# Row-number hand-over to the gathers moved to the Vector engine, and the field products rescheduled around the interactions

A Trainium2 kernel in raw Bass, reviewed for correctness before it was run.

## The reference

~~~python
import numpy as np
import jax
import jax.numpy as jnp
def _softmax(x, axis=-1):
    return jax.nn.softmax(x, axis=axis)
def _gelu(x):
    return jax.nn.gelu(x, approximate=True)
def _silu(x):
    return jax.nn.silu(x)
def _sigmoid(x):
    return jax.nn.sigmoid(x)
def _layernorm(x, axis=-1, eps=1e-05):
    m = jnp.mean(x, axis=axis, keepdims=True)
    v = jnp.var(x, axis=axis, keepdims=True)
    return (x - m) / jnp.sqrt(v + eps)
def _scatter_add(tgt, idx, src, axis=0):
    return tgt.at[idx].add(src)
def _segment_sum(src, seg, n):
    return jax.ops.segment_sum(src, seg, n)
kernel_name = 'mk_rec_standalone_d1_rec_r8_21c91a'
def setup_inputs(seed: int=0):
    np.random.seed(seed)
    _w = jnp.asarray
    def _rec_inputs():
        import jax
        import jax.numpy as jnp
        _rk = jax.random.key(seed)
        r_dense = -0.00338568 + 1.0005 * jax.random.normal(jax.random.fold_in(_rk, 1), (512, 13), jnp.float32)
        r_sparse_idx = jnp.stack([jax.random.randint(jax.random.fold_in(jax.random.fold_in(_rk, 2), 0), (512,), 2, 12500, jnp.int32), jax.random.randint(jax.random.fold_in(jax.random.fold_in(_rk, 2), 1), (512,), 1, 99999, jnp.int32), jax.random.randint(jax.random.fold_in(jax.random.fold_in(_rk, 2), 2), (512,), 0, 12500, jnp.int32), jax.random.randint(jax.random.fold_in(jax.random.fold_in(_rk, 2), 3), (512,), 5, 12500, jnp.int32), jax.random.randint(jax.random.fold_in(jax.random.fold_in(_rk, 2), 4), (512,), 20, 99993, jnp.int32), jax.random.randint(jax.random.fold_in(jax.random.fold_in(_rk, 2), 5), (512,), 0, 99993, jnp.int32), jax.random.randint(jax.random.fold_in(jax.random.fold_in(_rk, 2), 6), (512,), 2, 99999, jnp.int32), jax.random.randint(jax.random.fold_in(jax.random.fold_in(_rk, 2), 7), (512,), 2, 99995, jnp.int32), jax.random.randint(jax.random.fold_in(jax.random.fold_in(_rk, 2), 8), (512,), 0, 99999, jnp.int32), jax.random.randint(jax.random.fold_in(jax.random.fold_in(_rk, 2), 9), (512,), 2, 99986, jnp.int32), jax.random.randint(jax.random.fold_in(jax.random.fold_in(_rk, 2), 10), (512,), 4, 99999, jnp.int32), jax.random.randint(jax.random.fold_in(jax.random.fold_in(_rk, 2), 11), (512,), 15, 99999, jnp.int32), jax.random.randint(jax.random.fold_in(jax.random.fold_in(_rk, 2), 12), (512,), 0, 99989, jnp.int32), jax.random.randint(jax.random.fold_in(jax.random.fold_in(_rk, 2), 13), (512,), 5, 99990, jnp.int32), jax.random.randint(jax.random.fold_in(jax.random.fold_in(_rk, 2), 14), (512,), 2, 99996, jnp.int32), jax.random.randint(jax.random.fold_in(jax.random.fold_in(_rk, 2), 15), (512,), 3, 99994, jnp.int32), jax.random.randint(jax.random.fold_in(jax.random.fold_in(_rk, 2), 16), (512,), 0, 99998, jnp.int32), jax.random.randint(jax.random.fold_in(jax.random.fold_in(_rk, 2), 17), (512,), 13, 99998, jnp.int32), jax.random.randint(jax.random.fold_in(jax.random.fold_in(_rk, 2), 18), (512,), 10, 12498, jnp.int32), jax.random.randint(jax.random.fold_in(jax.random.fold_in(_rk, 2), 19), (512,), 0, 99999, jnp.int32), jax.random.randint(jax.random.fold_in(jax.random.fold_in(_rk, 2), 20), (512,), 0, 99995, jnp.int32), jax.random.randint(jax.random.fold_in(jax.random.fold_in(_rk, 2), 21), (512,), 1, 99998, jnp.int32), jax.random.randint(jax.random.fold_in(jax.random.fold_in(_rk, 2), 22), (512,), 1, 99997, jnp.int32), jax.random.randint(jax.random.fold_in(jax.random.fold_in(_rk, 2), 23), (512,), 2, 99989, jnp.int32), jax.random.randint(jax.random.fold_in(jax.random.fold_in(_rk, 2), 24), (512,), 6, 12500, jnp.int32), jax.random.randint(jax.random.fold_in(jax.random.fold_in(_rk, 2), 25), (512,), 2, 99995, jnp.int32)], axis=1)
        return (r_dense, r_sparse_idx)
    r_dense, r_sparse_idx = _rec_inputs()
    def _L0_rec_setup():
        import jax, jax.numpy as jnp
        import numpy as np
        B, NF, D, V, NDENSE = (2048, 26, 64, 12500, 13)
        key = jax.random.key(seed)
        ks = jax.random.split(key, 16)
        s = 0.05
        return {'dense': jax.random.normal(ks[0], (B, NDENSE), jnp.float32), 'sparse_idx': jax.random.randint(ks[1], (B, NF), 0, V), 'emb_tables': jax.random.normal(ks[2], (NF, V, D), jnp.float32) * s, 'dw1': jax.random.normal(ks[3], (NDENSE, D), jnp.float32) * s, 'db1': jnp.zeros((D,), jnp.float32), 'dw2': jax.random.normal(ks[4], (D, D), jnp.float32) * s, 'db2': jnp.zeros((D,), jnp.float32), 'ow1': jax.random.normal(ks[5], ((NF + 1) * D + NF * (NF + 1) // 2, 512), jnp.float32) * s, 'ob1': jnp.zeros((512,), jnp.float32), 'ow2': jax.random.normal(ks[6], (512, 256), jnp.float32) * s, 'ob2': jnp.zeros((256,), jnp.float32), 'ow3': jax.random.normal(ks[7], (256, 128), jnp.float32) * s, 'ob3': jnp.zeros((128,), jnp.float32), 'ow4': jax.random.normal(ks[8], (128, 1), jnp.float32) * s, 'ob4': jnp.zeros((1,), jnp.float32)}
    _L0_rec_all = _L0_rec_setup()
    _L0_rec_in = {k: v for k, v in _L0_rec_all.items() if k in ('emb_tables', 'dw1', 'db1', 'dw2', 'db2', 'ow1', 'ob1', 'ow2', 'ob2', 'ow3', 'ob3', 'ow4', 'ob4')}
    del _L0_rec_all
    return {'r_dense': r_dense, 'r_sparse_idx': r_sparse_idx, 'L0_rec_emb_tables': _L0_rec_in['emb_tables'], 'L0_rec_dw1': _L0_rec_in['dw1'], 'L0_rec_db1': _L0_rec_in['db1'], 'L0_rec_dw2': _L0_rec_in['dw2'], 'L0_rec_db2': _L0_rec_in['db2'], 'L0_rec_ow1': _L0_rec_in['ow1'], 'L0_rec_ob1': _L0_rec_in['ob1'], 'L0_rec_ow2': _L0_rec_in['ow2'], 'L0_rec_ob2': _L0_rec_in['ob2'], 'L0_rec_ow3': _L0_rec_in['ow3'], 'L0_rec_ob3': _L0_rec_in['ob3'], 'L0_rec_ow4': _L0_rec_in['ow4'], 'L0_rec_ob4': _L0_rec_in['ob4']}
def reference(r_dense, r_sparse_idx, L0_rec_emb_tables, L0_rec_dw1, L0_rec_db1, L0_rec_dw2, L0_rec_db2, L0_rec_ow1, L0_rec_ob1, L0_rec_ow2, L0_rec_ob2, L0_rec_ow3, L0_rec_ob3, L0_rec_ow4, L0_rec_ob4):
    import jax
    import jax.numpy as jnp
    def _L0_rec_ref(dense, sparse_idx, emb_tables, dw1, db1, dw2, db2, ow1, ob1, ow2, ob2, ow3, ob3, ow4, ob4):
        import jax, jax.numpy as jnp
        import numpy as np
        B, NF, D, V, NDENSE = (2048, 26, 64, 12500, 13)
        h = jax.nn.relu(dense @ dw1 + db1)
        dense_emb = jax.nn.relu(h @ dw2 + db2)
        f_ids = jnp.arange(emb_tables.shape[0])[None, :]
        sparse_emb = emb_tables[f_ids, sparse_idx]
        emb = jnp.concatenate([dense_emb[:, None, :], sparse_emb], axis=1)
        inter = jnp.einsum('bfd,bgd->bfg', emb, emb)
        iu0, iu1 = jnp.triu_indices(emb.shape[1], k=1)
        pairs = inter[:, iu0, iu1]
        z = jnp.concatenate([emb.reshape(emb.shape[0], -1), pairs], axis=1)
        z = jax.nn.relu(z @ ow1 + ob1)
        z = jax.nn.relu(z @ ow2 + ob2)
        z = jax.nn.relu(z @ ow3 + ob3)
        return z @ ow4 + ob4
    y = _L0_rec_ref(r_dense, r_sparse_idx, L0_rec_emb_tables, L0_rec_dw1, L0_rec_db1, L0_rec_dw2, L0_rec_db2, L0_rec_ow1, L0_rec_ob1, L0_rec_ow2, L0_rec_ob2, L0_rec_ow3, L0_rec_ob3, L0_rec_ow4, L0_rec_ob4)
    return y
_drawn_inputs = setup_inputs
def setup_inputs(seed=0):
    import zlib
    import numpy as np
    out = dict(_drawn_inputs(seed))
    spreads = {'L0_rec_db1': (0.0, 0.1),
     'L0_rec_db2': (0.0, 0.1),
     'L0_rec_ob1': (0.0, 0.1),
     'L0_rec_ob2': (0.0, 0.1),
     'L0_rec_ob3': (0.0, 0.1)}
    factors = {}
    for name, (base, spread) in spreads.items():
        noise = np.random.default_rng([zlib.crc32(name.encode()), seed]).standard_normal(out[name].shape)
        drawn = base * np.exp(spread * noise) if base else spread * noise
        out[name] = jnp.asarray(drawn.astype(out[name].dtype))
    for name, factor in factors.items():
        out[name] = (out[name] * factor).astype(out[name].dtype)
    return out
~~~

## The kernel before

This version passed the check below.

~~~python
from contextlib import ExitStack
import concourse.bass as bass
from concourse import mybir
B = 512
NF = 26
V = 12500
D = 64
ND = 13
NE = NF + 1
H1, H2, H3 = 512, 256, 128
P = 128
TILES = B // P
FIELD_CHUNKS = NF // 2
QUAD = 32
SLOTS = 7
QUAD_SLOTS = [6, 6, 7, 7]
PLACES = 4 * SLOTS
DENSE_PLACE = SLOTS - 1
IDLE_PLACE = 2 * SLOTS - 1
SPARSE_PLACES = [SLOTS * q + s for q in range(4) for s in range(QUAD_SLOTS[q])]
ONES_ROW = PLACES
CHUNKS = FIELD_CHUNKS + SLOTS
W_FIRST = 4
W_GROUP = 2
W_GROUPS = CHUNKS // W_GROUP
W_RING = 5
FREE_AT = {0: 4, 8: 8, 16: 12, 24: 13}
HALF = P // 2
GRPS = HALF // 4
AHEAD = 5
LAG = 5
FIRST, LAST = 0, TILES - 1
DENSE_X, DENSE_W1, DENSE_W2, DENSE_B1, DENSE_B2 = 0, B, B + D, B + 2 * D, B + 2 * D + 1
DENSE_COLS = B + 2 * D + 2
IDENT, OW2, OW3 = 0, P, P + 4 * H2
OW4 = OW3 + 2 * H3
OB2, OB3, OB4 = OW4 + 1, OW4 + 3, OW4 + 4
SMALL_COLS = OW4 + 5
F32 = mybir.dt.float32
F32R = mybir.dt.float32r
I32 = mybir.dt.int32
ACT = mybir.ActivationFunctionType
ALU = mybir.AluOpType
def build(nc, idx, tables, dense_pack, small_pack, w1, out):
    with ExitStack() as ctx:
        def sb(name, shape, dt=F32):
            return ctx.enter_context(nc.sbuf_tensor(name, shape, dt))
        def ps(name, shape):
            return ctx.enter_context(nc.psum_tensor(name, shape, F32))
        def sem(name):
            return ctx.enter_context(nc.semaphore(name))
        idx_raw = sb("idx_raw", [P, TILES, NF], I32)
        idx_wrap = sb("idx_wrap", [P, TILES, NF], I32)
        idx_pos = sb("idx_pos", [P, TILES, NF], I32)
        idx_lim = sb("idx_lim", [P, TILES, NF], I32)
        table_base = sb("table_base", [P, TILES, NF], I32)
        rows = sb("rows", [P, TILES, NF], I32)
        tile_rows = sb("tile_rows", [P, 2, NF], I32)
        gathered = sb("gathered", [P, NF, D])
        dense_sb = sb("dense_sb", [D, DENSE_COLS])
        small = sb("small", [P, SMALL_COLS])
        dense_h = sb("dense_h", [D, B])
        dense_emb = sb("dense_emb", [D, B])
        w_raw = sb("w_raw", [P, W_RING, W_GROUP, H1])
        w_hi = sb("w_hi", [P, CHUNKS, H1], F32R)
        w_lo = sb("w_lo", [P, CHUNKS, H1], F32R)
        emb = sb("emb", [P, PLACES, P])
        x_hi = sb("x_hi", [P, FIELD_CHUNKS, P], F32R)
        x_lo = sb("x_lo", [P, FIELD_CHUNKS, P], F32R)
        pairs = sb("pairs", [P, SLOTS, P])
        p_hi = sb("p_hi", [P, SLOTS, P], F32R)
        p_lo = sb("p_lo", [P, SLOTS, P], F32R)
        z1 = sb("z1", [P, H1])
        z1t = sb("z1t", [P, H1 // P, P])
        z2t = sb("z2t", [P, H2 // P, P])
        z3t = sb("z3t", [P, P])
        y = sb("y", [1, B])
        ident = small[:, IDENT:IDENT + P]
        ow2 = small[:, OW2:OW2 + 4 * H2].rearrange("p (k n) -> p k n", k=4)
        ow3 = small[:, OW3:OW3 + 2 * H3].rearrange("p (k n) -> p k n", k=2)
        ow4 = small[:, OW4:OW4 + 1]
        turned = [ps(f"turned{i}", [P, 512]) for i in range(2)]
        acc = ps("acc", [P, H1])
        inter = [ps(f"inter{i}", [P, 512]) for i in range(2)]
        bank_a, bank_b = (ps(f"bank_{x}", [P, 512]) for x in "ab")
        dense_mm1, dense_mm2 = bank_a[0:D, :], bank_b[0:D, :]
        z1_turned = [bank_a[:, 0:2 * P], bank_b[:, 0:2 * P]]
        z2_ps = [bank_a[:, 0:P], bank_b[:, 0:P]]
        z3_ps = bank_a[:, 0:P]
        y_ps = bank_b[0:1, 0:P]
        idx_in = sem("idx_in")
        base_made = sem("base_made")
        idx_step = sem("idx_step")
        rows_ready = sem("rows_ready")
        rows_copied = sem("rows_copied")
        dense_in = sem("dense_in")
        small_in = sem("small_in")
        w_in = [sem(f"w_in{i}") for i in range(W_RING)]
        w_hi_done = sem("w_hi_done")
        w_lo_done = sem("w_lo_done")
        dense_mm = sem("dense_mm")
        dense_act = sem("dense_act")
        ones_set = sem("ones_set")
        chunk_in = [sem(f"chunk_in{c}") for c in range(FIELD_CHUNKS)]
        chunk_free = sem("chunk_free")
        hi_done = sem("hi_done")
        raw_done = sem("raw_done")
        pool_went_on = sem("pool_went_on")
        pe_went_on = sem("pe_went_on")
        lo_done = sem("lo_done")
        dense_placed = sem("dense_placed")
        inter_done = sem("inter_done")
        moved_act = sem("moved_act")
        moved_dve = sem("moved_dve")
        p_hi_done = sem("p_hi_done")
        p_lo_done = sem("p_lo_done")
        acc_done = sem("acc_done")
        z1_done = sem("z1_done")
        z1_turn = sem("z1_turn")
        z1t_done = sem("z1t_done")
        z2_mm = sem("z2_mm")
        z2_act = sem("z2_act")
        z2_dve = sem("z2_dve")
        z3_mm = sem("z3_mm")
        z3_act = sem("z3_act")
        y_mm = sem("y_mm")
        y_done = sem("y_done")
        y_out = sem("y_out")
        block = ctx.enter_context(nc.Block())
        SPLIT_SLOTS = [(0, 2), (2, 4), (4, SLOTS)]
        PARTS = len(SPLIT_SLOTS)
        def place(s):
            return SPARSE_PLACES[s]
        def move(copy, k, quads):
            for j in quads:
                for q in range(4):
                    top = QUAD_SLOTS[q]
                    src = inter[k][QUAD * j:QUAD * j + PLACES, 0:GRPS * PLACES] \
                        .rearrange("p (n g) -> p n g", g=PLACES)[:, :, SLOTS * q:SLOTS * q + top]
                    dst = pairs[QUAD * q:QUAD * q + PLACES, 0:top, HALF * k:HALF * (k + 1)] \
                        .rearrange("p s (n j) -> p n s j", j=4)[:, :, :, j]
                    last = copy(dst, src)
            return last
        @block.sync
        def _(sp):
            sp.dma_start(idx_raw[:], idx).then_inc(idx_in, 16)
            for g in range(W_GROUPS):
                if g >= W_RING:
                    sp.wait_ge(w_lo_done, g - W_RING + 1)
                sp.dma_start(w_raw[:, g % W_RING], w1[:, g * W_GROUP:(g + 1) * W_GROUP, :]) \
                  .then_inc(w_in[g % W_RING], 16)
            sp.wait_ge(y_done, TILES)
            sp.dma_start(out, y[:]).then_inc(y_out, 16)
            sp.wait_ge(y_out, 16)
        @block.gpsimd
        def _(pool):
            nc.gpsimd.iota(table_base[:], pattern=[[0, TILES], [V, NF]], base=0,
                           channel_multiplier=0).then_inc(base_made, 1)
            pool.wait_ge(rows_ready, 1)
            with pool.Fori(0, TILES // 2) as pair:
                for half in range(2):
                    t = pair * 2 + half
                    nc.gpsimd.tensor_copy(tile_rows[:, half, :], rows[:, bass.ds(t, 1), :]) \
                      .then_inc(rows_copied, 1)
                    pool.wait_ge(rows_copied, t + 1)
                    for s in range(NF):
                        c = s // 2
                        if s in FREE_AT:
                            pool.wait_ge(chunk_free, t * FIELD_CHUNKS + FREE_AT[s])
                            pool.sem_inc(pool_went_on, 1)
                        pool.indirect_dma_start(
                            out=gathered[:, s, :], out_offset=None, in_=tables,
                            in_offset=bass.IndirectOffsetOnAxis(ap=tile_rows[:, half, s:s + 1], axis=0),
                        ).then_inc(chunk_in[c], 16)
        @block.tensor
        def _(pe):
            pe.sem_inc(chunk_free, FIELD_CHUNKS)
            pe.wait_ge(dense_in, 16)
            nc.tensor.matmul(dense_mm1, dense_sb[0:ND, DENSE_W1:DENSE_W1 + D],
                             dense_sb[0:ND, DENSE_X:DENSE_X + B], start=True, stop=True).then_inc(dense_mm, 1)
            pe.wait_ge(dense_act, 1)
            nc.tensor.matmul(dense_mm2, dense_sb[:, DENSE_W2:DENSE_W2 + D],
                             dense_h[:], start=True, stop=True).then_inc(dense_mm, 1)
            pe.wait_ge(small_in, 16)
            def product(hi, lo, chunk, first=False, last=False):
                nc.tensor.matmul(acc[:], hi, w_hi[:, chunk, :], start=first, stop=False)
                nc.tensor.matmul(acc[:], hi, w_lo[:, chunk, :], start=False, stop=False)
                return nc.tensor.matmul(acc[:], lo, w_hi[:, chunk, :], start=False, stop=last)
            def turn(t, c):
                pe.wait_ge(chunk_in[c], t * 32 + 32)
                if c >= 2:
                    pe.wait_ge(raw_done, t * NF + 2 * (c - 1))
                nc.tensor.transpose(turned[c % 2][:, 0:P], gathered[:, 2 * c:2 * c + 2, :]
                                    .rearrange("p f d -> p (f d)"), ident).then_inc(chunk_free, 1)
            def field_product(t, c):
                if c % W_GROUP == 0:
                    pe.wait_ge(w_lo_done, c // W_GROUP + 1)
                pe.wait_ge(lo_done, t * FIELD_CHUNKS + c + 1)
                product(x_hi[:, c, :], x_lo[:, c, :], c, first=(c == 0))
            def interactions(t):
                pe.wait_ge(raw_done, (t + 1) * NF)
                pe.wait_ge(dense_placed, t + 1)
                pe.sem_inc(pe_went_on, 1)
                for b in range(P):
                    k, j, n = b // HALF, b % 4, b % HALF // 4
                    mm = nc.tensor.matmul(inter[k][QUAD * j:QUAD * j + PLACES, n * PLACES:(n + 1) * PLACES],
                                          emb[0:D, :, b], emb[0:D, :, b], start=True, stop=True)
                    if b % HALF == HALF - 1:
                        mm.then_inc(inter_done, 1)
                    if b % HALF == HALF//2 - 1:
                        field_product(t, FIELD_CHUNKS - LAG + k)
            def pair_product(t, part):
                pe.wait_ge(p_lo_done, t * PARTS + part + 1)
                pe.wait_ge(w_lo_done, W_GROUPS)
                for s in range(*SPLIT_SLOTS[part]):
                    mm = product(p_hi[:, s, :], p_lo[:, s, :], FIELD_CHUNKS + s, last=(s == SLOTS - 1))
                if part == PARTS - 1:
                    mm.then_inc(acc_done, 1)
            def z1_to_features(t):
                for k in range(H1 // P):
                    if k % 2 == 0:
                        pe.wait_ge(z1_done, t * 2 + k // 2 + 1)
                    mm = nc.tensor.transpose(z1_turned[k // 2][:, k % 2 * P:(k % 2 + 1) * P],
                                             z1[:, k * P:(k + 1) * P], ident)
                    if k % 2:
                        mm.then_inc(z1_turn, 1)
            def layer2(t):
                for m in range(H2 // P):
                    for k in range(H1 // P):
                        if m == 0 and k % 2 == 0:
                            pe.wait_ge(z1t_done, t * 2 + k // 2 + 1)
                        mm = nc.tensor.matmul(z2_ps[m], ow2[:, k, m * P:(m + 1) * P],
                                              z1t[:, k, :], start=(k == 0), stop=(k == H1 // P - 1))
                    mm.then_inc(z2_mm, 1)
            def layer3(t):
                pe.wait_ge(z2_act, t + 1)
                nc.tensor.matmul(z3_ps, ow3[:, 0, :], z2t[:, 0, :], start=True, stop=False)
                pe.wait_ge(z2_dve, t + 1)
                nc.tensor.matmul(z3_ps, ow3[:, 1, :], z2t[:, 1, :], start=False, stop=True) \
                  .then_inc(z3_mm, 1)
            def layer4(t):
                pe.wait_ge(z3_act, t + 1)
                nc.tensor.matmul(y_ps, ow4, z3t[:], start=True, stop=True).then_inc(y_mm, 1)
            for c in range(AHEAD):
                turn(0, c)
                if c >= LAG:
                    field_product(0, c - LAG)
            for c in range(AHEAD - LAG, AHEAD):
                field_product(0, c)
            with pe.Fori(0, LAST) as t:
                for c in range(AHEAD, FIELD_CHUNKS):
                    turn(t, c)
                    if AHEAD <= c - LAG:
                        field_product(t, c - LAG)
                interactions(t)
                for c in range(FIELD_CHUNKS - LAG+2, FIELD_CHUNKS):
                    field_product(t, c)
                turn(t + 1, 0)
                turn(t + 1, 1)
                pair_product(t, 0)
                turn(t + 1, 2)
                pair_product(t, 1)
                turn(t + 1, 3)
                pair_product(t, 2)
                z1_to_features(t)
                field_product(t + 1, 0)
                turn(t + 1, 4)
                field_product(t + 1, 1)
                layer2(t)
                field_product(t + 1, 2)
                layer3(t)
                field_product(t + 1, 3)
                layer4(t)
                field_product(t + 1, 4)
            for c in range(AHEAD, FIELD_CHUNKS):
                turn(LAST, c)
                if AHEAD <= c - LAG:
                    field_product(LAST, c - LAG)
            interactions(LAST)
            for c in range(FIELD_CHUNKS - LAG+2, FIELD_CHUNKS):
                field_product(LAST, c)
            for part in range(PARTS):
                pair_product(LAST, part)
            z1_to_features(LAST)
            layer2(LAST)
            layer3(LAST)
            layer4(LAST)
        @block.scalar
        def _(act):
            act.dma_start(dense_sb[:], dense_pack).then_inc(dense_in, 16)
            act.dma_start(small[:], small_pack).then_inc(small_in, 16)
            act.wait_ge(dense_mm, 1)
            nc.scalar.activation(dense_h[:], dense_mm1, ACT.Relu,
                                 bias=dense_sb[:, DENSE_B1:DENSE_B1 + 1]).then_inc(dense_act, 1)
            act.wait_ge(dense_mm, 2)
            nc.scalar.activation(dense_emb[:], dense_mm2, ACT.Relu,
                                 bias=dense_sb[:, DENSE_B2:DENSE_B2 + 1]).then_inc(dense_act, 1)
            def weights_hi(g):
                act.wait_ge(w_in[g % W_RING], 16 * (g // W_RING + 1))
                nc.scalar.activation(w_hi[:, g * W_GROUP:(g + 1) * W_GROUP, :], w_raw[:, g % W_RING],
                                     ACT.Copy).then_inc(w_hi_done, 1)
            for g in range(W_FIRST):
                weights_hi(g)
            act.wait_ge(small_in, 16)
            def raw(t, c):
                bank = turned[c % 2]
                act.wait_ge(chunk_free, t * FIELD_CHUNKS + FIELD_CHUNKS + c + 1)
                nc.scalar.activation(emb[:, place(2 * c), :], bank[:, 0:P], ACT.Copy).then_inc(raw_done, 1)
                nc.scalar.activation(emb[0:D, place(2 * c + 1), :], bank[D:P, 0:P], ACT.Copy) \
                  .then_inc(raw_done, 1)
            def moves(t):
                for k in range(2):
                    act.wait_ge(inter_done, t * 2 + k + 1)
                    move(lambda dst, src: nc.scalar.activation(dst, src, ACT.Copy), k, (0, 1)) \
                        .then_inc(moved_act, 1)
                act.wait_ge(moved_act, t * 2 + 2)
                act.wait_ge(moved_dve, t * 2 + 2)
            def pairs_hi(part):
                part = slice(*SPLIT_SLOTS[part])
                nc.scalar.activation(p_hi[:, part, :], pairs[:, part, :], ACT.Copy).then_inc(p_hi_done, 1)
            def z1_relu(t):
                act.wait_ge(acc_done, t + 1)
                for k in range(2):
                    half = slice(k * H1 // 2, (k + 1) * H1 // 2)
                    nc.scalar.activation(z1[:, half], acc[:, half], ACT.Relu).then_inc(z1_done, 1)
            def z2_z3_relu(t):
                act.wait_ge(z2_mm, t * 2 + 1)
                nc.scalar.activation(z2t[:, 0, :], z2_ps[0], ACT.Relu,
                                     bias=small[:, OB2:OB2 + 1]).then_inc(z2_act, 1)
                act.wait_ge(z3_mm, t + 1)
                nc.scalar.activation(z3t[:], z3_ps, ACT.Relu,
                                     bias=small[:, OB3:OB3 + 1]).then_inc(z3_act, 1)
            for c in range(AHEAD):
                raw(0, c)
            for g in range(W_FIRST, W_GROUPS):
                weights_hi(g)
            with act.Fori(0, LAST) as t:
                for c in range(AHEAD, FIELD_CHUNKS):
                    raw(t, c)
                moves(t)
                for part in range(PARTS):
                    pairs_hi(part)
                for c in range(3):
                    raw(t + 1, c)
                z1_relu(t)
                for c in range(3, AHEAD):
                    raw(t + 1, c)
                z2_z3_relu(t)
            for c in range(AHEAD, FIELD_CHUNKS):
                raw(LAST, c)
            moves(LAST)
            for part in range(PARTS):
                pairs_hi(part)
            z1_relu(LAST)
            z2_z3_relu(LAST)
        @block.vector
        def _(dve):
            dve.wait_ge(idx_in, 16)
            nc.vector.tensor_scalar(idx_wrap[:], idx_raw[:], 0, V, ALU.is_lt, ALU.mult).then_inc(idx_step, 1)
            dve.wait_ge(idx_step, 1)
            nc.vector.tensor_tensor(idx_pos[:], idx_raw[:], idx_wrap[:], ALU.add).then_inc(idx_step, 1)
            dve.wait_ge(idx_step, 2)
            nc.vector.tensor_scalar(idx_lim[:], idx_pos[:], 0, V - 1, ALU.max, ALU.min).then_inc(idx_step, 1)
            dve.wait_ge(idx_step, 3)
            dve.wait_ge(base_made, 1)
            nc.vector.tensor_tensor(rows[:], idx_lim[:], table_base[:], ALU.add).then_inc(rows_ready, 1)
            nc.vector.memset(pairs[:], 1.0).then_inc(ones_set, 1)
            nc.vector.memset(emb[:, IDLE_PLACE, :], 0.0).then_inc(ones_set, 1)
            def weights_lo(g):
                dve.wait_ge(w_hi_done, g + 1)
                part = slice(g * W_GROUP, (g + 1) * W_GROUP)
                nc.vector.tensor_tensor(w_lo[:, part, :], w_raw[:, g % W_RING], w_hi[:, part, :],
                                        ALU.subtract).then_inc(w_lo_done, 1)
            for g in range(W_FIRST):
                weights_lo(g)
            dve.wait_ge(dense_act, 2)
            dve.wait_ge(ones_set, 2)
            dve.wait_ge(small_in, 16)
            def dense_place(t):
                tile = bass.ds(t * P, P)
                if t is not FIRST:
                    dve.wait_ge(p_lo_done, t * PARTS)
                nc.vector.tensor_copy(emb[0:D, DENSE_PLACE, :], dense_emb[:, tile])
                nc.vector.tensor_copy(pairs[0:D, SLOTS - 1, :], dense_emb[:, tile]).then_inc(dense_placed, 1)
            def split(t, c):
                x = emb[:, place(2 * c), :]
                dve.wait_ge(raw_done, t * NF + 2 * c + 1)
                nc.vector.tensor_copy(x_hi[:, c, :], x).then_inc(hi_done, 1)
                dve.wait_ge(hi_done, t * FIELD_CHUNKS + c + 1)
                nc.vector.tensor_tensor(x_lo[:, c, :], x, x_hi[:, c, :], ALU.subtract).then_inc(lo_done, 1)
            def moves(t):
                for k in range(2):
                    dve.wait_ge(inter_done, t * 2 + k + 1)
                    move(nc.vector.tensor_copy, k, (2, 3)).then_inc(moved_dve, 1)
            def pairs_lo(t, part):
                dve.wait_ge(p_hi_done, t * PARTS + part + 1)
                part = slice(*SPLIT_SLOTS[part])
                nc.vector.tensor_tensor(p_lo[:, part, :], pairs[:, part, :], p_hi[:, part, :],
                                        ALU.subtract).then_inc(p_lo_done, 1)
            def z1_features(t):
                for k in range(2):
                    dve.wait_ge(z1_turn, t * 2 + k + 1)
                    nc.vector.tensor_copy(z1t[:, 2 * k:2 * k + 2, :],
                                          z1_turned[k].rearrange("p (k b) -> p k b", k=2)).then_inc(z1t_done, 1)
            def z2_and_y(t):
                dve.wait_ge(z2_mm, t * 2 + 2)
                nc.vector.tensor_scalar(z2t[:, 1, :], z2_ps[1], small[:, OB2 + 1:OB2 + 2], 0.0,
                                        ALU.add, ALU.max).then_inc(z2_dve, 1)
                dve.wait_ge(y_mm, t + 1)
                nc.vector.tensor_scalar(y[:, bass.ds(t * P, P)], y_ps, small[0:1, OB4:OB4 + 1], None,
                                        ALU.add).then_inc(y_done, 1)
            dense_place(FIRST)
            for c in range(AHEAD):
                split(0, c)
            for g in range(W_FIRST, W_GROUPS):
                weights_lo(g)
            with dve.Fori(0, LAST) as t:
                for c in range(AHEAD, FIELD_CHUNKS):
                    split(t, c)
                moves(t)
                for part in range(PARTS):
                    pairs_lo(t, part)
                dense_place(t + 1)
                for c in range(3):
                    split(t + 1, c)
                z1_features(t)
                for c in range(3, AHEAD):
                    split(t + 1, c)
                z2_and_y(t)
            for c in range(AHEAD, FIELD_CHUNKS):
                split(LAST, c)
            moves(LAST)
            for part in range(PARTS):
                pairs_lo(LAST, part)
            z1_features(LAST)
            z2_and_y(LAST)
def lay_out(inputs):
    import numpy as np
    def given(name):
        return np.asarray(inputs[name])
    ow1 = given("L0_rec_ow1")
    w1 = np.zeros((P, CHUNKS, H1), ow1.dtype)
    fields = ow1[D:NE * D].reshape(FIELD_CHUNKS, P, H1)
    w1[:, 0:FIELD_CHUNKS] = fields.transpose(1, 0, 2)
    places = [DENSE_PLACE, *SPARSE_PLACES]
    for g in range(1, NE):
        q, slot = divmod(places[g], SLOTS)
        for f in range(g):
            pair = NE * D + f * NE - f * (f + 1) // 2 + g - f - 1
            w1[QUAD * q + places[f], FIELD_CHUNKS + slot] = ow1[pair]
    w1[0:D, CHUNKS - 1] = ow1[0:D]
    w1[ONES_ROW, FIELD_CHUNKS] = given("L0_rec_ob1")
    dense_pack = np.zeros((D, DENSE_COLS), ow1.dtype)
    dense_pack[0:ND, DENSE_X:DENSE_X + B] = given("r_dense").T
    dense_pack[0:ND, DENSE_W1:DENSE_W1 + D] = given("L0_rec_dw1")
    dense_pack[:, DENSE_W2:DENSE_W2 + D] = given("L0_rec_dw2")
    dense_pack[:, DENSE_B1] = given("L0_rec_db1")
    dense_pack[:, DENSE_B2] = given("L0_rec_db2")
    small = np.zeros((P, SMALL_COLS), ow1.dtype)
    small[:, IDENT:IDENT + P] = np.eye(P, dtype=ow1.dtype)
    small[:, OW2:OW2 + 4 * H2] = given("L0_rec_ow2").reshape(4, P, H2).transpose(1, 0, 2).reshape(P, -1)
    small[:, OW3:OW3 + 2 * H3] = given("L0_rec_ow3").reshape(2, P, H3).transpose(1, 0, 2).reshape(P, -1)
    small[:, OW4:OW4 + 1] = given("L0_rec_ow4")
    small[:, OB2:OB2 + 2] = given("L0_rec_ob2").reshape(2, P).T
    small[:, OB3] = given("L0_rec_ob3")
    small[0, OB4] = given("L0_rec_ob4")[0]
    idx = given("r_sparse_idx").reshape(TILES, P, NF).transpose(1, 0, 2)
    return {
        "idx": np.ascontiguousarray(idx),
        "tables": given("L0_rec_emb_tables").reshape(NF * V, D),
        "dense_pack": dense_pack,
        "small_pack": small,
        "w1": w1,
    }
def kernel(**inputs):
    import concourse.bacc as bacc
    from concourse.bass_utils import run_bass_kernel_spmd
    nc = bacc.Bacc("TRN2", target_bir_lowering=False, num_devices=1)
    arrays = lay_out(inputs)
    args = [nc.dram_tensor(name, a.shape, mybir.dt.from_np(a.dtype), kind="ExternalInput").ap()
            for name, a in arrays.items()]
    out = nc.dram_tensor("out", (1, B), F32, kind="ExternalOutput").ap()
    build(nc, *args, out)
    got = run_bass_kernel_spmd(nc, [arrays], core_ids=[0])
    return got.results[0]["out"].reshape(B, 1)
~~~

## The change

The change lets the first tile's gathers start sooner: the Vector engine computes that tile's row numbers first, straight into `tile_rows`. It computes the other three tiles afterwards and copies one tile's rows into the spare slot at the head of each trip, so the Pool engine no longer copies anything. On the Tensor engine the field products follow their transposes by three chunks instead of five. The three products left over run at the ends of the two interaction halves, where they cover the moves out of PSUM.

~~~diff
--- before.py
+++ after.py
@@ -27,9 +27,10 @@
 FREE_AT = {0: 4, 8: 8, 16: 12, 24: 13}
 HALF = P // 2
 GRPS = HALF // 4
 AHEAD = 5
-LAG = 5
+LAG = 3
+LEFT = range(FIELD_CHUNKS - LAG, FIELD_CHUNKS)
 FIRST, LAST = 0, TILES - 1
 DENSE_X, DENSE_W1, DENSE_W2, DENSE_B1, DENSE_B2 = 0, B, B + D, B + 2 * D, B + 2 * D + 1
 DENSE_COLS = B + 2 * D + 2
 IDENT, OW2, OW3 = 0, P, P + 4 * H2
@@ -91,9 +92,9 @@
         idx_in = sem("idx_in")
         base_made = sem("base_made")
         idx_step = sem("idx_step")
         rows_ready = sem("rows_ready")
-        rows_copied = sem("rows_copied")
+        rows_done = sem("rows_done")
         dense_in = sem("dense_in")
         small_in = sem("small_in")
         w_in = [sem(f"w_in{i}") for i in range(W_RING)]
         w_hi_done = sem("w_hi_done")
@@ -155,15 +156,12 @@
         @block.gpsimd
         def _(pool):
             nc.gpsimd.iota(table_base[:], pattern=[[0, TILES], [V, NF]], base=0,
                            channel_multiplier=0).then_inc(base_made, 1)
-            pool.wait_ge(rows_ready, 1)
             with pool.Fori(0, TILES // 2) as pair:
                 for half in range(2):
                     t = pair * 2 + half
-                    nc.gpsimd.tensor_copy(tile_rows[:, half, :], rows[:, bass.ds(t, 1), :]) \
-                      .then_inc(rows_copied, 1)
-                    pool.wait_ge(rows_copied, t + 1)
+                    pool.wait_ge(rows_ready, t + 1)
                     for s in range(NF):
                         c = s // 2
                         if s in FREE_AT:
                             pool.wait_ge(chunk_free, t * FIELD_CHUNKS + FREE_AT[s])
@@ -206,10 +204,10 @@
                     mm = nc.tensor.matmul(inter[k][QUAD * j:QUAD * j + PLACES, n * PLACES:(n + 1) * PLACES],
                                           emb[0:D, :, b], emb[0:D, :, b], start=True, stop=True)
                     if b % HALF == HALF - 1:
                         mm.then_inc(inter_done, 1)
-                    if b % HALF == HALF//2 - 1:
-                        field_product(t, FIELD_CHUNKS - LAG + k)
+                        for c in [LEFT[:1], LEFT[1:]][k]:
+                            field_product(t, c)
             def pair_product(t, part):
                 pe.wait_ge(p_lo_done, t * PARTS + part + 1)
                 pe.wait_ge(w_lo_done, W_GROUPS)
                 for s in range(*SPLIT_SLOTS[part]):
@@ -252,10 +250,8 @@
                     turn(t, c)
                     if AHEAD <= c - LAG:
                         field_product(t, c - LAG)
                 interactions(t)
-                for c in range(FIELD_CHUNKS - LAG+2, FIELD_CHUNKS):
-                    field_product(t, c)
                 turn(t + 1, 0)
                 turn(t + 1, 1)
                 pair_product(t, 0)
                 turn(t + 1, 2)
@@ -276,10 +272,8 @@
                 turn(LAST, c)
                 if AHEAD <= c - LAG:
                     field_product(LAST, c - LAG)
             interactions(LAST)
-            for c in range(FIELD_CHUNKS - LAG+2, FIELD_CHUNKS):
-                field_product(LAST, c)
             for part in range(PARTS):
                 pair_product(LAST, part)
             z1_to_features(LAST)
             layer2(LAST)
@@ -355,16 +349,23 @@
             z2_z3_relu(LAST)
         @block.vector
         def _(dve):
             dve.wait_ge(idx_in, 16)
-            nc.vector.tensor_scalar(idx_wrap[:], idx_raw[:], 0, V, ALU.is_lt, ALU.mult).then_inc(idx_step, 1)
-            dve.wait_ge(idx_step, 1)
-            nc.vector.tensor_tensor(idx_pos[:], idx_raw[:], idx_wrap[:], ALU.add).then_inc(idx_step, 1)
-            dve.wait_ge(idx_step, 2)
-            nc.vector.tensor_scalar(idx_lim[:], idx_pos[:], 0, V - 1, ALU.max, ALU.min).then_inc(idx_step, 1)
-            dve.wait_ge(idx_step, 3)
-            dve.wait_ge(base_made, 1)
-            nc.vector.tensor_tensor(rows[:], idx_lim[:], table_base[:], ALU.add).then_inc(rows_ready, 1)
+            def row_numbers(n, tiles, to, done):
+                nc.vector.tensor_scalar(idx_wrap[:, tiles, :], idx_raw[:, tiles, :], 0, V, ALU.is_lt, ALU.mult) \
+                  .then_inc(idx_step, 1)
+                dve.wait_ge(idx_step, n + 1)
+                nc.vector.tensor_tensor(idx_pos[:, tiles, :], idx_raw[:, tiles, :], idx_wrap[:, tiles, :],
+                                        ALU.add).then_inc(idx_step, 1)
+                dve.wait_ge(idx_step, n + 2)
+                nc.vector.tensor_scalar(idx_lim[:, tiles, :], idx_pos[:, tiles, :], 0, V - 1, ALU.max, ALU.min) \
+                  .then_inc(idx_step, 1)
+                dve.wait_ge(idx_step, n + 3)
+                dve.wait_ge(base_made, 1)
+                nc.vector.tensor_tensor(to, idx_lim[:, tiles, :], table_base[:, tiles, :], ALU.add) \
+                  .then_inc(done, 1)
+            row_numbers(0, slice(0, 1), tile_rows[:, 0:1, :], rows_ready)
+            row_numbers(3, slice(1, TILES), rows[:, 1:TILES, :], rows_done)
             nc.vector.memset(pairs[:], 1.0).then_inc(ones_set, 1)
             nc.vector.memset(emb[:, IDLE_PLACE, :], 0.0).then_inc(ones_set, 1)
             def weights_lo(g):
                 dve.wait_ge(w_hi_done, g + 1)
@@ -413,9 +414,12 @@
             for c in range(AHEAD):
                 split(0, c)
             for g in range(W_FIRST, W_GROUPS):
                 weights_lo(g)
+            dve.wait_ge(rows_done, 1)
             with dve.Fori(0, LAST) as t:
+                nc.vector.tensor_copy(tile_rows[:, bass.ds((t + 1) % 2, 1), :], rows[:, bass.ds(t + 1, 1), :]) \
+                  .then_inc(rows_ready, 1)
                 for c in range(AHEAD, FIELD_CHUNKS):
                     split(t, c)
                 moves(t)
                 for part in range(PARTS):
~~~

## The check

The check is the build for the chip, then a run in the instruction-level simulator with its race detector on. The run must end, and the outputs must be finite and agree with the reference within bounds. The ways it can end:

A. it passes
B. a data race: two accesses to the same memory (SBUF, PSUM or DRAM) that nothing orders, a PSUM bank conflict among them
C. a semaphore race: a wait that different increments can meet, or an increment or clear that is not ordered with a wait and can change what the wait sees
D. deadlock or hang: instructions wait on each other for ever, whether the build finds the cycle, the simulator stops, or the run times out
E. NaN or inf turns up in an output or on the way
F. wrong values: finite, but they differ from the reference by more than the check allows
G. a read of memory that was never written or still holds another tile's data, or an access out of bounds
H. the build refuses the kernel: no space, an operand or instruction that the hardware rules do not allow, or a check of the builder such as low-precision accumulation
I. the chip stops the program with an error

## The review, before the run

**`tile_rows`, the buffer with new ownership.** The Vector engine now writes it and the Pool gathers read it.
- Write before read: `pool.wait_ge(rows_ready, t + 1)` asks for 1, 2, 3, 4. `row_numbers(0, ...)` gives 1, and the copies of trips 0, 1, 2 give 2, 3, 4. All increments come from one in-order engine.
- Slot match: Pool uses `half`, which is t % 2. Trip t writes slot `(t + 1) % 2` with `rows[t + 1]`.
- Reuse: trip 1 overwrites slot 0, which tile 0's gathers read. Before trip 1 the Vector engine has passed `split(0, 12)`, whose wait is `raw_done` ≥ 25. ScalarE reaches 25 only after `chunk_free` ≥ 26, and PE reaches that only after `chunk_in[c]` ≥ 32 for all 13 chunks. Both gathers of each chunk have therefore completed. Trip 2 on slot 1 follows the same chain for tile 1, where `chunk_in` must reach 64.

**`rows` and the index scratch.** `rows[:, 0]` is never written, and the copies read only 1, 2, 3. `idx_step` reaches 3 in the first call and 6 in the second, against waits 1–3 and 4–6. The scratch slices of the two calls are disjoint. `rows_done` is awaited before the loop, which covers the same-engine read after write. Row numbers stay below 325000, so the fp32 path described in the Trainium skill's "VectorE: DVE Perf Modes" is exact.

**Deadlock through the new dependency.** Tile t+1's gathers now need the Vector engine to enter trip t.
- Trip 0 starts after the splits of chunks 0–4 of tile 0 and all `weights_lo`. None of these needs tile 1.
- Trip 1 starts after `split(1, 0..4)` and `z2_and_y(0)`, which need only tile 1's gathers, already released by count 2.
- Trip 2 is the same one tile later. There is no cycle.

**Field products, LAG = 3.**
- Prologue: 0 and 1 after turns 3 and 4, then `range(2, 5)`, giving 0–4 once each.
- Trip: the condition `AHEAD <= c - LAG` holds for c = 8..12, giving 5–9.
- `interactions`: `LEFT` is 10, 11, 12. Chunk 10 runs after b = 63; 11 and 12 run after b = 127, because the inner `for` sits under `b % HALF == HALF - 1`.
- All 13 run once per tile, in the same order, with `start` only at 0. The epilogue matches.
- Odd chunks rely on the even chunk's `w_lo_done` wait, which still comes first.

**Waits met by the earlier products.** `field_product(0, 0)` after turn 3 needs `split(0, 0)`, hence `raw(0, 0)`. `field_product(t, 5)` after turn 8 needs `split(t, 5)`, whose transpose is already issued. Chunks 11 and 12 need `lo_done` up to 13(t+1); the Vector engine issues those splits before `moves(t)`, so it does not wait on `inter_done` first.

**`x_hi` and `x_lo` reuse.** `split(t+1, c)` waits for `raw`, which waits for `turn(t+1, c)`. That transpose follows every `field_product(t, ...)` on PE, so the reads finish first.

**PSUM.** `turned[0..1]` at `turn(t+1, 0)` is covered by the `raw_done` ≥ 26(t+1) wait in `interactions`. `acc` is restarted only after `z1_to_features(t)` has waited for both halves of `z1_done`. `inter[k]` is rewritten only after `dense_placed` and `raw_done` of the next tile, both behind the moves. Products write `acc`, a bank apart from the one being moved.

**`gathered`.** The `FREE_AT` counts are untouched. `rows_copied` has no remaining use.

**Least trusted place.** It is `bass.ds((t + 1) % 2, 1)`: a remainder of a loop register inside a destination slice. The earlier code used only sums and products of loop values. If the builder lowers it, its range 0..1 fits the two slots. The neighbouring slot is being read meanwhile, which is safe provided the detector works with actual addresses.

A 0.82, B 0.05, C 0.02, D 0.02, E 0.005, F 0.015, G 0.01, H 0.055, I 0.005

Forecast: A

## The result

The version passed the check.

## Which parts matter

Each of these was run through the same check:

- the change without its part at lines 359 to 418 (from `nc.vector.tensor_scalar(idx_wrap[:], idx_raw[:], 0, V, ALU.is_lt, ALU.`) of the kernel before: read memory that it had not written, or went out of bounds ("RuntimeError: Attempt to read data for sbuf tensor tile_rows (id: 12) accessed memory that's uninitialized")

## Why

**Who fills `tile_rows`.** The change removes the Pool engine's copy, so the Vector engine is the only writer. It writes slot 0 in `row_numbers(0, slice(0, 1), tile_rows[:, 0:1, :], rows_ready)` and one slot per trip in the copy at the head of its loop.

The left-out run settles that this part is needed. Without it the Vector engine fills `rows` but not `tile_rows`, and raises `rows_ready` once. That is enough for the first `pool.wait_ge(rows_ready, t + 1)`, and the gathers are the only readers of `tile_rows`. The run stopped on "Attempt to read data for sbuf tensor tile_rows (id: 12) accessed memory that's uninitialized".

**Count against slot.** The first call raises `rows_ready` to 1, and the copies of trips 0, 1 and 2 raise it to 2, 3 and 4. Pool asks for 1 to 4 and reads slot `half`, which is t % 2. Trip t writes slot `(t + 1) % 2` with tile t+1.

With `t % 2` in the copy, trip 0 would overwrite slot 0. At that point the Vector engine's splits have gone no further than `split(0, 4)`, so gathers of chunks 5 to 12 could still be using it (not run).

**Reuse of a slot.** Trip 1 overwrites slot 0. Before it, the Vector engine has passed `split(0, 12)`, which waits for `raw_done` 25. `raw(0, 12)` waits for `chunk_free` 26: the initial 13 and all thirteen transposes of tile 0. Each transpose waits for `chunk_in[c]` at 32, so both gathers of every chunk have landed. Trip 2 and slot 1 repeat this for tile 1, with `chunk_in` at 64.

**Place of the copy in the trip.** In the Vector engine's code the copy stands before `split(t + 1, c)` of the same trip. Those splits need `raw(t + 1, c)`, then `turn(t + 1, c)`, then gathers that wait for `rows_ready` t + 2. If the copy stood after them, the Vector engine would wait for gathers that wait for its own later instruction (not run).

**`rows` and the scratch.** `dve.wait_ge(rows_done, 1)` before the loop orders the write of `rows` ahead of all three copies, although one engine does both. `rows[:, 0]` is never written, and the copies read 1, 2 and 3 only. `idx_step` runs to 3 and then to 6, against waits of 1–3 and 4–6.

**Each field product once.** With `LAG = 3` the prologue does 0 to 4. A trip does 5 to 9 through `AHEAD <= c - LAG` for c from 8 to 12, and `LEFT` gives 10 to 12. The loop under `b % HALF == HALF - 1` runs twice per tile: 10 after b = 63, then 11 and 12 after b = 127.

The deleted tail loop had to go. `range(FIELD_CHUNKS - LAG+2, FIELD_CHUNKS)` is now 12 alone, so keeping it would add chunk 12 twice and give wrong values (not run).

**`x_hi`, `x_lo` and `acc`.** `split(t+1, c)` waits, through `raw`, for `turn(t+1, c)`, which stands after every `field_product(t, ...)` in the Tensor engine's code. `acc` restarts at chunk 0, after `z1_to_features(t)` has waited for both `z1_done` halves.

**What is not settled.** The left-out run stops at a read of `tile_rows` and says nothing about the new `LAG`. The reuse order and the product counts rest on the code and on the full version's pass with the race detector on.

## On a chip

The pass does not show that the first gathers start sooner or that the Tensor engine idles less, because nothing was timed. The Trainium skill's SBUF page says a Vector instruction in a 2-port mode can hold up GpSimd's descriptor writing, so the `tensor_scalar` steps of the second `row_numbers` call, which can now run beside tile 0's gathers, and the copies now on the Vector engine could still delay gathers on a chip; no run here measures that.

## The review in hindsight

The forecast was right. The deciding step was the reuse chain: "trip 1 overwrites slot 0, which tile 0's gathers read", followed from `split(0, 12)` through `raw_done` 25 and `chunk_free` 26 to `chunk_in[c]` at 32. That closed one hazard of the change, a Vector write into a buffer that in-flight gathers read.

The deadlock section also asked the right question, namely what the Vector engine must finish before each copy. It did not say that the copy has to stand ahead of `split(t + 1, c)` within its own trip; its trip-by-trip walk uses that order without naming it.

The least trusted place, `bass.ds((t + 1) % 2, 1)`, turned out harmless: the builder took the remainder in a slice and the race detector raised nothing. Giving it a few per cent under H was a fair doubt, since no earlier line of the kernel took a remainder of a loop register; the other remainders are of Python integers.

## What to carry to other kernels

When the producer of a small buffer moves to another engine, check at least three things: that the new producer writes every slot before the count that releases its reader, that the slot formula matches the reader's, and that the writer has already waited, even indirectly, for every reader of the old contents to complete. A count that releases a reader says nothing by itself about the data: in the left-out run the first wait could be met while `tile_rows` had never been written. When a lag constant changes, list the index ranges of prologue, loop body and remainder again with numbers and see that each index appears once.
